# A change to a kernel

A Trainium2 kernel in raw Bass. Each change is traced through the code before it is run; then its result is given, and at the end why.

## The inputs

From the reference program:

~~~python
kernel_name = 'mk_xattn_ffn_d2_seqx_r8_094b08'
~~~

The reference program's inputs, by name, type and shape:

~~~text
x: float32 [4, 512, 128]
ctx_1024: float32 [4, 154, 128]
mask_BxSxS2_if1: int32 [4, 512, 154]
L0_xattn_W_Q: float32 [128, 1024]
L0_xattn_W_K: float32 [128, 1024]
L0_xattn_W_V: float32 [128, 1024]
L0_xattn_W_O: float32 [1024, 128]
L0_xattn_ln_gamma: float32 [128]
L0_xattn_ln_beta: float32 [128]
L0_ffn_sim_matrix: float32 [128, 16]
L0_ffn_gates: float32 [16]
L0_ffn_q_proj: float32 [16, 128, 64]
L0_ffn_k_proj: float32 [16, 128, 64]
L0_ffn_v_proj: float32 [16, 128, 64]
L0_ffn_o_proj: float32 [16, 64, 128]
L1_xattn_W0: float32 [128, 128]
L1_xattn_b0: float32 [128]
L1_xattn_W1: float32 [128, 128]
L1_xattn_b1: float32 [128]
L1_xattn_W2: float32 [128, 128]
L1_xattn_b2: float32 [128]
L1_xattn_W3: float32 [128, 128]
L1_xattn_b3: float32 [128]
L1_ffn_Wr: float32 [8, 128]
L1_ffn_br: float32 [8]
L1_ffn_W1: float32 [8, 512, 128]
L1_ffn_b1: float32 [8, 512]
L1_ffn_W2: float32 [8, 128, 512]
L1_ffn_b2: float32 [8, 128]
L1_ffn_gamma: float32 [128]
L1_ffn_beta: float32 [128]
~~~

## The kernel

This version passes the check below. Parts that the changes do not touch are left out, as marked.

~~~python
from contextlib import ExitStack
import numpy as np
import concourse.bass as bass
from concourse import mybir
ALU = mybir.AluOpType
ACT = mybir.ActivationFunctionType
AX = mybir.AxisListType
F32 = mybir.dt.float32
F32R = mybir.dt.float32r
BF16 = mybir.dt.bfloat16
I32 = mybir.dt.int32
B, S, D, SK = 4, 512, 128, 154
P = 128
NT = S // P
KT = 32
KP = P + KT
TAIL = SK - P
H0, DK0 = 16, 64
NE = 16
DH = 64
H1, DK1 = 16, 8
NG = 4
NX, F = 8, 512
FC = F // P
VZP = P + DK1
VTP = P + 4 * DK1
LN_EPS = 1e-5
NEG = -1e9
HUGE = 1e30
MAGIC = 1597463007.0
SCALE1 = float(DK1) ** -0.5
def constants():
# ... lines 33 to 38 left out
    after = i[None, :] > i[:, None]
# ... lines 40 to 49 left out
    pick = np.tile(np.eye(NE, dtype=np.float32), (3, 1))
    pick8 = np.tile(np.eye(NX, dtype=np.float32), (3, 1))
# ... lines 52 to 62 left out
DVE_STEPS, FIRST_STEPS, LAST_STEPS, POOL_STEPS = 137, 15, 24, 4
class Signal:
    def __init__(self, sem, per_batch):
        self.sem, self.per_batch = sem, per_batch
    def after(self, b, k):
        assert 1 <= k <= self.per_batch
        return b * self.per_batch + k
def program(nc, a, out):
    ctx = ExitStack()
    with ctx:
        def sb(name, shape, dt=F32):
            return ctx.enter_context(nc.sbuf_tensor(name, shape, dt))
        def sem(name):
            return ctx.enter_context(nc.semaphore(name))
        def sig(name, per_batch):
            return Signal(sem(name), per_batch)
        duo = [ctx.enter_context(nc.psum_tensor(f"duo{n}", [P, 2, 512], F32)) for n in range(4)]
        bank = [duo[n // 2][:, n % 2] for n in range(8)]
# ... lines 81 to 85 left out
        ones_b = sb("ones_b", [P, P], BF16)
# ... lines 87 to 100 left out
        w_att = sb("w_att", [P, 4, D])
        b_att = sb("b_att", [P, 4])
        bq = sb("bq", [P, 1])
# ... lines 104 to 128 left out
        hT = sb("hT", [P, S])
# ... lines 130 to 152 left out
        def arena(*specs):
            with ExitStack() as own:
                return [own.enter_context(nc.sbuf_tensor(n, sh, dt)) for n, sh, dt in specs]
# ... lines 156 to 179 left out
        ks_t, qm, q_hi, q_lo, pm, mx = arena(
            ("ks_t", [P, NG, P], F32R), ("qm", [P, S], F32),
            ("q_hi", [P, S], F32R), ("q_lo", [P, S], F32R), ("pm", [P, 4, S], F32), ("mx", [P, NT, H1], F32))
        kv_f, k_hi, k_lo = y_rows[:].rearrange("p t c -> p (t c)")[:, 0:KP], hT_hi[:, 0:KP], hT_lo[:, 0:KP]
        _, qf, rz = arena(("folded_keys", [P, 2 * H0 * KP], F32), ("qf", [P, S], F32), ("rz", [P, S], F32))
        _, g_f = arena(("first_scores", [P, 2 * H0 * KP + (NG + 10) * S], F32), ("g_f", [P, 6, 3 * KP], F32))
        _, ks, qs, nm, mask_i, maskT_i, mz, mz_T = arena(
            ("gated_buffers", [P, 16 * S], F32), ("ks", [P, NG, 4, KP], F32R), ("qs", [P, NG, S], F32R),
            ("nm", [P, NT, NG, 32], F32), ("mask_i", [P, NT, SK], I32), ("maskT_i", [P, 2, S], I32),
            ("mz", [P, NT, SK], BF16), ("mz_T", [P, 2, S], BF16))
# ... lines 190 to 230 left out
        mask_padded, fixed_ready = sig("mask_padded", 1), sig("fixed_ready", 3)
        krep_psum, ks_ready, kst_ready, v8_psum, v8_stored = (
            sig("krep_psum", 4), sig("ks_ready", 4), sig("kst_ready", 1), sig("v8_psum", 1), sig("v8_stored", 1))
        q_psum, qf_ready, count_psum, q_masked, q_hi_ready, q_lo_ready = (
            sig("q_psum", 1), sig("qf_ready", 1), sig("count_psum", 1), sig("q_masked", 1), sig("q_hi_ready", 1),
            sig("q_lo_ready", 1))
        qrep_psum, qs_ready, smax_psum, smax_used = (
            sig("qrep_psum", 4), sig("qs_ready", 4), sig("smax_psum", 16), sig("smax_used", 16))
        nm_ready, nmT_psum, nm_stored = sig("nm_ready", 1), sig("nmT_psum", 1), sig("nm_stored", NG)
        st_psum, pm_ready, pm_used = sig("st_psum", 20), sig("pm_ready", 20), sig("pm_used", 20)
        pv_normed = sig("pv_normed", 1)
        item_psum, item_stored = sig("item_psum", NX + NX * FC), sig("item_stored", NX + NX * FC)
        hid_used, ex_added = sig("hid_used", NX * FC), sig("ex_added", NX)
        b2_psum, acc_begun, back4_psum = sig("b2_psum", 1), sig("acc_begun", 1), sig("back4_psum", 1)
        POOL_HEADS = [12, 13, 14, 15]
        DVE_HEADS = [h for h in range(H0) if h not in POOL_HEADS]
        MIXED = [0, 1, 12, 2, 3, 13, 4, 5, 14, 6, 7, 15, 8, 9, 10, 11]
        EARLY_MAX = 4
        FRONT_BANK = [5, 1, 2]
        U_BANK = [2, 1, 3, 2, 1]
        FOLD_HEADS = [0, 1, 8, 9]
        S_BANK, PT_BANK = [1, 2, 3, 1], [0, 2, 3, 0]
        BC_BANK = [0, 1] * (NE // 2) + [0, 2] * (NE // 4)
        KREP_BANK = [2, 0, 1, 3]
        ST_TILES = [(0, None), (1, None)] + [(h // 4, h % 4) for h in range(8)] + \
            [(2, None), (3, None)] + [(h // 4, h % 4) for h in range(8, H1)]
        v8_bank = bank[7][:, 2 * P:4 * P]
        v_bank = bank[0][:, 0:NT * DH].rearrange("p (i d) -> p i d", d=DH)
        vzt_own = vz_t[:].rearrange("p (g c) -> p g c", c=VTP)
        def weight_item(e):
            return (FC + 1) * e
        def hidden_item(c):
            return c + c // FC + 1
        def rwT_bank(n, rows_):
            return bank[n].bitcast(BF16)[0:rows_, 0:S]
        def apart(eng):
            eng.sem_inc(passed, 1)
        def one(table, e, n=P):
            return table[:, e:e + 1].to_broadcast([table.shape[0], n])
        def g_main(t, h, k):
            return t[:, h * P:(h + k) * P].rearrange("p (h c) -> p h c", c=P)
        def g_tail(t, h, k):
            at = H0 * P + h * KT
            return t[:, at:at + k * KT].rearrange("p (h c) -> p h c", c=KT)
        def rows(t):
            return t.rearrange("p (t c) -> p t c", c=D)
        block = ctx.enter_context(nc.Block())
        @block.sync
        def _(sp):
            def load_x(b):
                sp.dma_start(x_in[:], a["x"][b].rearrange("(t p) c -> p t c", p=P)).then_inc(x_loaded.sem, 16)
            def load_ctx(b):
                sp.dma_start(ctx_T[:, 0:SK], a["ctx_T"][b]).then_inc(ctx_loaded.sem, 16)
            def load_masks(b):
                sp.dma_start(mask_i[:], a["mask"][b].rearrange("(t p) k -> p t k", p=P)).then_inc(mask_loaded.sem, 16)
                sp.dma_start(maskT_i[:, 0, :], a["mask_T"][b][0:P, :]).then_inc(mask_loaded.sem, 16)
                for j in range(4):
                    sp.dma_start(maskT_i[32 * j:32 * j + TAIL, 1, :], a["mask_T"][b][P:SK, :]).then_inc(
                        mask_loaded.sem, 16)
            sp.dma_start(mats[:], a["c_mats"]).then_inc(mats_loaded, 16)
# ... lines 291 to 298 left out
            for dst, src in ((sim[:], a["sim"]), (gate[:], a["gates"].partition_broadcast(P)),
# ... lines 300 to 302 left out
                             (ln1[:, 1], a["beta1"].partition_broadcast(P)),
                             (w_att[:], a["w_att"]), (b_att[:], a["b_att"]), (w_r[:], a["w_r"]),
                             (b_r[:], a["b_r"].partition_broadcast(P)), (b1[:], a["b1"]),
                             (bo_rows[:], a["b3"].partition_broadcast(P)),
# ... lines 307 to 317 left out
            def batch(b, more):
                sp.wait_ge(mask_padded.sem, mask_padded.after(b, 1))
                apart(sp)
                load_masks(b)
                if more:
                    sp.wait_ge(h_ready.sem, h_ready.after(b, 4))
                    apart(sp)
                    load_x(b + 1)
                    sp.wait_ge(v8_stored.sem, v8_stored.after(b, 1))
                    sp.wait_ge(k_full.sem, k_full.after(b, 1))
                    apart(sp)
                    load_ctx(b + 1)
            def store(b):
                sp.wait_ge(out_ready.sem, out_ready.after(b, 1))
                apart(sp)
                sp.dma_start(out[b].rearrange("(t p) c -> p t c", p=P), x4_rows[:]).then_inc(out_stored.sem, 16)
                sp.wait_ge(out_stored.sem, out_stored.after(b, 16))
                apart(sp)
# ... lines 336 to 345 left out
        def _(pool):
            pool.memset(ctx_T[:, SK:KP], 0.0).then_inc(pads_zeroed, 1)
            def batch(b):
                steps = [0]
                def link(ins):
                    steps[0] += 1
                    ins.then_inc(pool_step.sem, 1)
                    pool.wait_ge(pool_step.sem, pool_step.after(b, steps[0]))
                pool.wait_ge(h1_ready.sem, h1_ready.after(b, 4))
                pool.tensor_tensor(x_in[:], x_in[:], ln0[:, 1].unsqueeze(1).to_broadcast([P, NT, D]), ALU.add).then_inc(
# ... lines 356 to 390 left out
                apart(pool)
                pool.tensor_copy(ks[96:P], maxrow[96:P].unsqueeze(1).to_broadcast([32, NG, 4, KP])).then_inc(
                    fixed_ready.sem, 1)
                pool.wait_ge(fixed_ready.sem, fixed_ready.after(b, 3))
                pool.wait_ge(mask_loaded.sem, mask_loaded.after(b, 96))
                apart(pool)
                pool.tensor_scalar(mz[:], mask_i[:], 0.0, None, ALU.is_equal).then_inc(mz_ready.sem, 1)
                pool.tensor_scalar(mz_T[:], maskT_i[:], 0.0, None, ALU.is_equal).then_inc(mz_ready.sem, 1)
                pool.wait_ge(h_ready.sem, h_ready.after(b, 8))
                pool.tensor_tensor(x_rows[:], x_rows[:], bo_rows[:].unsqueeze(1).to_broadcast([P, NT, D]),
                                   ALU.add).then_inc(x_rows_biased.sem, 1)
                assert steps[0] == POOL_STEPS
            def last_beta(b):
                pool.wait_ge(h_ready.sem, h_ready.after(b, 12))
                pool.tensor_tensor(x4_rows[:], x4_rows[:], ln1[:, 1].unsqueeze(1).to_broadcast([P, NT, D]),
                                   ALU.add).then_inc(x4_biased.sem, 1)
            def low_keys(b):
                for n in range(6):
                    k = min(3, H0 - 3 * n)
                    pool.wait_ge(g_stored.sem, g_stored.after(b, n + 1))
                    src = g_f[:, n, 0:KP * k].rearrange("p (h c) -> p h c", c=KP)
                    pool.tensor_tensor(g_main(g_lo, 3 * n, k), src[:, :, 0:P], g_main(g_hi, 3 * n, k), ALU.subtract)
                    pool.tensor_tensor(g_tail(g_lo, 3 * n, k), src[:, :, P:KP], g_tail(g_hi, 3 * n, k),
                                       ALU.subtract).then_inc(g_lo_ready.sem, 1)
# ... lines 415 to 430 left out
        def _(act):
            def store_folds(n0, n1):
                for n in range(n0, n1):
                    act.wait_ge(fold_ready, n + 1)
                    dst, scale = (mq, DK0 ** -0.5) if n < 4 else (mo, 1.0)
                    h = FOLD_HEADS[n % 4]
                    act.activation(dst[:, h:h + 7:2], bank[n].rearrange("p (h c) -> p h c", c=D), ACT.Copy,
                                   scale=scale).then_inc(fold_stored, 1)
            def round_w1():
                act.wait_ge(experts_loaded, 16)
                for n in range(4):
                    w = bass.ts(n, NX * F // 4)
                    act.activation(w1_hi[:, w], w1_raw[:, w], ACT.Copy).then_inc(w1_rounded, 1)
            def expert_items(b, c0, c1):
                for c in range(c0, c1):
                    e, j = divmod(c, FC)
                    if j == 0:
# ... lines 448 to 450 left out
                        act.activation(rw_b[:, e % 3], bank[4 + weight_item(e) % 2], ACT.Copy).then_inc(
                            item_stored.sem, 1)
                    act.wait_ge(item_psum.sem, item_psum.after(b, hidden_item(c) + 1))
                    if c >= 3:
                        act.wait_ge(hid_used.sem, hid_used.after(b, c - 2))
                    act.activation(hid[:, c % 3], bank[4 + hidden_item(c) % 2], ACT.Relu, bias=b1[:, c:c + 1]).then_inc(
                        item_stored.sem, 1)
            def store_h1T(b):
                act.wait_ge(h1T_psum.sem, h1T_psum.after(b, 1))
                act.activation(hT_hi[:], bank[4], ACT.Copy).then_inc(h1T_hi_ready.sem, 1)
            def store_keys(b, *jobs):
                for n in jobs:
                    k = min(3, H0 - 3 * n)
                    act.wait_ge(g_psum.sem, g_psum.after(b, n + 1))
                    src = bank[FRONT_BANK[n % 3]][:, 0:KP * k]
                    own = src.rearrange("p (h c) -> p h c", c=KP)
                    act.activation(g_main(g_hi, 3 * n, k), own[:, :, 0:P], ACT.Copy)
                    act.activation(g_tail(g_hi, 3 * n, k), own[:, :, P:KP], ACT.Copy)
                    act.activation(g_f[:, n, 0:KP * k], src, ACT.Copy).then_inc(g_stored.sem, 1)
            def store_scores(b, t0, t1):
                for t in range(t0, t1):
                    act.wait_ge(sc_psum.sem, sc_psum.after(b, t + 1))
                    act.activation(sc[:, t], bank[FRONT_BANK[t % 3]], ACT.Copy).then_inc(sc_stored.sem, 1)
            def store_values(b, n0, n1):
                for n in range(n0, n1):
                    act.wait_ge(u_psum.sem, u_psum.after(b, n + 1))
                    dst = u_main[:, 4 * n:4 * n + 4] if n < 4 else u_tail[:]
                    act.activation(dst.rearrange("p h c -> p (h c)"), bank[U_BANK[n]], ACT.Copy).then_inc(u_stored.sem, 1)
            def batch(b, behind=True, more=True):
                def items(c0, c1):
                    if behind:
                        expert_items(b - 1, c0, c1)
                items(0, 2)
                store_values(b, 2, 5)
                items(2, 4)
                for n, h in enumerate(MIXED):
                    if h in POOL_HEADS:
                        act.wait_ge(less_pool.sem, less_pool.after(b, NG + POOL_HEADS.index(h) + 1))
                    else:
                        act.wait_ge(less_dve.sem, less_dve.after(b, DVE_HEADS.index(h) + 1))
                    act.activation(sc[:, NG + h], sc[:, NG + h], ACT.Exp).then_inc(exp_ready.sem, 1)
                    if n in (3, 8, 13):
                        items(4 + n // 5, 5 + n // 5)
                items(7, 8)
                for g in range(NG):
                    act.wait_ge(less_pool.sem, less_pool.after(b, g + 1))
                    act.activation(sc[:, g], sc[:, g], ACT.Exp).then_inc(exp_ready.sem, 1)
                items(8, 10)
                act.wait_ge(o_psum.sem, o_psum.after(b, 1))
                act.activation(oT[:], bank[0], ACT.Copy).then_inc(oT_stored.sem, 1)
                if behind:
                    items(10, 20)
                else:
                    round_w1()
                act.wait_ge(h_ready.sem, h_ready.after(b, 4))
                for t in range(NT):
                    act.activation(y_rows[:, t], h_rows[:, t], ACT.Square, accum_out=square_sums[:, t:t + 1]).then_inc(
                        squares_summed.sem, 1)
                act.wait_ge(hT_psum.sem, hT_psum.after(b, 1))
                act.activation(hT[:], bank[0], ACT.Copy).then_inc(hT_full.sem, 1)
                items(20, 24)
                act.wait_ge(gate_arg.sem, gate_arg.after(b, 1))
                act.activation(gated[:], gated[:], ACT.Exp).then_inc(gate_exp.sem, 1)
                items(24, 25)
                act.wait_ge(rwT_psum.sem, rwT_psum.after(b, 1))
                act.activation(rwT[:], rwT_bank(2, 3 * NE), ACT.Copy).then_inc(rwT_stored.sem, 1)
                items(25, 26)
                act.wait_ge(rh_used.sem, rh_used.after(b, NE))
                act.activation(q_T[:], bank[2][0:DH], ACT.Copy)
                act.activation(k_T[:], bank[2][DH:P], ACT.Copy)
                act.activation(v_T[:], bank[3][0:DH], ACT.Copy).then_inc(qkv_stored.sem, 1)
                act.wait_ge(v_psum.sem, v_psum.after(b, 1))
                act.activation(v_dup[:, :, 0], v_bank, ACT.Copy)
                act.activation(v_dup[:, :, 1], v_bank, ACT.Copy).then_inc(v_stored.sem, 1)
                items(26, 27)
                for i in range(NT):
                    n = P * (i + 1)
                    act.wait_ge(s_max.sem, s_max.after(b, i + 1))
                    act.activation(pa[:, i, 0:n], bank[S_BANK[i]][:, 0:n], ACT.Exp, bias=col[:, 0, i:i + 1],
                                   scale=DH ** -0.5, accum_out=col[:, 1, i:i + 1]).then_inc(p_exp.sem, 1)
                items(27, 28)
                for i in range(NT):
                    act.wait_ge(pT_psum.sem, pT_psum.after(b, i + 1))
# ... lines 534 to 538 left out
                act.wait_ge(v8_psum.sem, v8_psum.after(b, 1))
                act.activation(kv_f, bank[7][:, 0:KP], ACT.Identity, bias=b_att[:, 1:2]).then_inc(k_full.sem, 1)
                act.wait_ge(k_full.sem, k_full.after(b, 1))
                act.activation(k_hi, kv_f, ACT.Copy).then_inc(k_hi_ready.sem, 1)
                if not behind:
                    act.wait_ge(vz_loaded, 32)
                act.activation(vz[:].rearrange("p (h c) -> p h c", c=VZP)[:, :, 0:DK1],
                               v8_bank[:, 0:P].rearrange("p (h d) -> p h d", d=DK1), ACT.Copy)
                for j in range(4):
                    q = slice(32 * j, 32 * j + 32)
                    ins = act.activation(vzt_own[q, :, DK1 * j:DK1 * j + DK1],
                                         v8_bank[q, P:2 * P].rearrange("p (g c) -> p g c", g=NG)[
                                             :, :, DK1 * j:DK1 * j + DK1], ACT.Copy)
                ins.then_inc(v8_stored.sem, 1)
                act.wait_ge(o_psum.sem, o_psum.after(b, 2))
                act.activation(oT[:], bank[3], ACT.Copy).then_inc(oT_stored.sem, 1)
                items(28, 31)
                act.wait_ge(hT_psum.sem, hT_psum.after(b, 2))
                act.activation(hT[:], bank[3], ACT.Copy).then_inc(hT_full.sem, 1)
                act.wait_ge(q_psum.sem, q_psum.after(b, 1))
                act.activation(qf[:], bank[1], ACT.Identity, bias=bq[:], scale=SCALE1).then_inc(qf_ready.sem, 1)
                act.wait_ge(ks_ready.sem, ks_ready.after(b, 4))
                act.wait_ge(fixed_ready.sem, fixed_ready.after(b, 3))
                act.activation(ks_t[:].rearrange("p g (j k) -> p g j k", j=4), ks[:, :, :, P:KP], ACT.Copy).then_inc(
                    kst_ready.sem, 1)
                act.wait_ge(q_masked.sem, q_masked.after(b, 1))
                act.activation(q_hi[:], qm[:], ACT.Copy).then_inc(q_hi_ready.sem, 1)
                items(31, 32)
                for g in range(NG):
                    act.wait_ge(qrep_psum.sem, qrep_psum.after(b, g + 1))
                    act.activation(qs[0:96, g], bank[g][0:96], ACT.Copy).then_inc(qs_ready.sem, 1)
                act.wait_ge(nmT_psum.sem, nmT_psum.after(b, 1))
                for g in range(NG):
                    act.activation(qs[96:104, g], bank[0][32 * g:32 * g + 8], ACT.Copy).then_inc(nm_stored.sem, 1)
                for t in range(NG + H1):
                    act.wait_ge(st_psum.sem, st_psum.after(b, t + 1))
# ... lines 575 to 583 left out
                act.wait_ge(hT_psum.sem, hT_psum.after(b, 3))
                act.activation(hT[:], bank[0], ACT.Copy).then_inc(hT_full.sem, 1)
                act.activation(h4_hi[:], bank[0], ACT.Copy).then_inc(h4T_hi_ready.sem, 1)
                if more:
# ... lines 588 to 605 left out
            act.wait_ge(direct_loaded, 16 * 15)
            act.activation(gate[:], gate[:], ACT.Exp, scale=-1.0).then_inc(gate_ready, 1)
            store_folds(4, 8)
            store_values(0, 0, 2)
# ... lines 610 to 615 left out
        def _(pe):
            def folds(n0, n1):
                for n in range(n0, n1):
                    for i in range(4):
                        h = FOLD_HEADS[n % 4] + 2 * i
                        q = slice(DK0 * (h % 2), DK0 * (h % 2) + DK0)
                        l, r = (wk_T, wq_T) if n < 4 else (wv_T, wo_n)
                        mm = pe.matmul(bank[n][:, bass.ts(i, P)], l[q, h // 2], r[q, h // 2], start=True, stop=True)
                    mm.then_inc(fold_ready, 1)
            def turn_in(h, dst, done=hT_psum):
                for i in range(NT):
                    mm = pe.transpose(dst[:, bass.ts(i, P)], h[:, i], ident)
                mm.then_inc(done.sem, 1)
            def turn_back(src, dst, done):
                for i in range(NT):
                    mm = pe.transpose(dst[:, bass.ts(i, P)], src[:, bass.ts(i, P)], ident)
                mm.then_inc(done.sem, 1)
            def split3(dst, hi, lo, m_hi, m_lo):
                pe.matmul(dst, hi, m_hi, start=True, stop=False)
                pe.matmul(dst, hi, m_lo, start=False, stop=False)
                return pe.matmul(dst, lo, m_hi, start=False, stop=True)
            def logits(dst, w, n):
                for i in range(NT):
                    mm = pe.matmul(dst[:, n * i:n * i + n], hT[:, bass.ts(i, P)], w, start=True, stop=True)
                mm.then_inc(logit_psum.sem, 1)
            def turn_weights(b, k, n, dst_rw):
                pe.wait_ge(rw_ready.sem, rw_ready.after(b, k))
                apart(pe)
                for i in range(NT):
                    mm = pe.transpose(dst_rw[:, bass.ts(i, P)], rw_parts[:, i, 0:3 * n], ident_b[:])
                mm.then_inc(rwT_psum.sem, 1)
            def expert_weights(b, e):
                i = weight_item(e)
                if i >= 2:
                    pe.wait_ge(item_stored.sem, item_stored.after(b, i - 1))
                pe.matmul(bank[4 + i % 2], one(pick8, e), rw4T[:], start=True, stop=True).then_inc(item_psum.sem, 1)
            def layer1(b, c):
                if c % FC == 0:
                    expert_weights(b, c // FC)
                i = hidden_item(c)
                if i >= 2:
                    pe.wait_ge(item_stored.sem, item_stored.after(b, i - 1))
                w = bass.ts(c, P)
                split3(bank[4 + i % 2], w1_hi[:, w], w1_lo[:, w], h4_hi[:], h4_lo[:]).then_inc(item_psum.sem, 1)
            def layer2(b, c):
                e, j = divmod(c, FC)
                if j == 0 and e >= 2:
                    pe.wait_ge(ex_added.sem, ex_added.after(b, e - 1))
                pe.wait_ge(item_stored.sem, item_stored.after(b, hidden_item(c) + 1))
                pe.matmul(bank[6 + e % 2], w2[:, c], hid[:, c % 3], start=(j == 0), stop=(j == FC - 1)).then_inc(
                    hid_used.sem, 1)
            def expert_steps(b, c0, c1):
                for half in range(int(2 * c0), int(2 * c1)):
                    c = half // 2
                    if half % 2 == 0:
                        layer2(b, c)
                    elif c + 2 < NX * FC:
                        layer1(b, c + 2)
            def turn_h1(b):
                pe.wait_ge(h1_ready.sem, h1_ready.after(b, 4))
                turn_in(h_rows, bank[4], h1T_psum)
            def folded_keys(b, *jobs):
                for n in jobs:
                    if n == 0:
                        pe.wait_ge(ctx_loaded.sem, ctx_loaded.after(b, 16))
                    if n >= 3:
                        pe.wait_ge(g_stored.sem, g_stored.after(b, n - 2))
                    for i in range(min(3, H0 - 3 * n)):
                        mm = pe.matmul(bank[FRONT_BANK[n % 3]][:, KP * i:KP * i + KP], mq[:, 3 * n + i], ctx_T[:],
                                       start=True, stop=True)
                    mm.then_inc(g_psum.sem, 1)
            def scores(b, t0, t1):
                for t in range(t0, t1):
                    if t == 0:
                        pe.wait_ge(h1T_lo_ready.sem, h1T_lo_ready.after(b, 1))
                    if t < NG:
                        pe.wait_ge(g_lo_ready.sem, g_lo_ready.after(b, (4 * t + 3) // 3 + 1))
                        pe.wait_ge(g_stored.sem, g_stored.after(b, min(6, t + 4)))
                    if t >= 3:
                        pe.wait_ge(sc_stored.sem, sc_stored.after(b, t - 2))
                    at = H0 * P + t * P if t < NG else (t - NG) * P
                    hi, lo = (g[:, at:at + P] for g in (g_hi, g_lo))
                    split3(bank[FRONT_BANK[t % 3]], hi, lo, hT_hi[:], hT_lo[:]).then_inc(sc_psum.sem, 1)
# ... lines 699 to 716 left out
            def turn_tails(b, n):
                pe.wait_ge(tail_max.sem, tail_max.after(b, n))
                pe.matmul(bank[0], (perm64, perm32)[n - 1], top_t[:], start=True, stop=True).then_inc(tail_turned.sem, 1)
            def batch(b, behind=True, more=True):
                def steps(c0, c1):
                    if behind:
                        expert_steps(b - 1, c0, c1)
# ... lines 724 to 755 left out
                def spread(table, n):
                    pe.matmul(bank[BC_BANK[n]], table, rwT[:], start=True, stop=True).then_inc(bc_psum.sem, 1)
                def spread_pair(n):
                    m = NE + n
                    pe.matmul(bank[BC_BANK[m]][0:DH], one(pick, 2 * n, DH), rwT[:], start=True, stop=True)
                    pe.matmul(bank[BC_BANK[m]][DH:P], one(pick, 2 * n + 1, DH), rwT[:], start=True,
                              stop=True).then_inc(bc_psum.sem, 1)
# ... lines 763 to 778 left out
                for i in range(NT):
# ... lines 780 to 782 left out
                    pe.matmul(dst[:, 0:P * (i + 1)], q_T[:, bass.ts(i, P)], k_T[:, 0:P * (i + 1)], start=True,
                              stop=False)
                    pe.matmul(dst[:, bass.ts(i, P)], ident_b[:], causal_b[:], start=False, stop=True).then_inc(
                        s_psum.sem, 1)
                pe.wait_ge(v_stored.sem, v_stored.after(b, 1))
# ... lines 788 to 801 left out
                spread_pair(1)
                if behind:
                    pe.wait_ge(ex_added.sem, ex_added.after(b - 1, 6))
                pe.matmul(bank[7][:, 0:KP], w_att[:, 1], ctx_T[:], start=True, stop=True)
                pe.matmul(v8_bank[:, 0:P], ctx_T[:, 0:P], w_att[:, 2], start=True, stop=True)
                for j in range(4):
                    mm = pe.matmul(v8_bank[32 * j:32 * j + 32, P:2 * P], ctx_T[:, P:KP], w_att[:, 2], start=True,
                                   stop=True, tile_position=(0, 32 * j))
                mm.then_inc(v8_psum.sem, 1)
                for n in range(NE // 2):
# ... lines 812 to 817 left out
                    if n + 2 < NE // 2:
                        spread_pair(n + 2)
                steps(26, 26.5)
                pe.wait_ge(oT_stored.sem, oT_stored.after(b, 2))
                turn_back(oT, bank[1], back_psum)
                pe.wait_ge(v8_stored.sem, v8_stored.after(b, 1))
                steps(26.5, 29.5)
                def keys(g):
                    q = slice(32 * g, 32 * g + 32)
                    dst = bank[KREP_BANK[g]][:, 0:KP]
                    pe.matmul(dst, rep[q, 0], k_hi[q], start=True, stop=False)
                    pe.matmul(dst, rep[q, 1], k_lo[q], start=False, stop=True).then_inc(krep_psum.sem, 1)
                pe.wait_ge(k_lo_ready.sem, k_lo_ready.after(b, 1))
                keys(0)
                keys(1)
                pe.wait_ge(h_ready.sem, h_ready.after(b, 8))
                turn_in(h_rows, bank[3])
                keys(2)
                pe.wait_ge(hT_full.sem, hT_full.after(b, 2))
                keys(3)
                pe.wait_ge(ks_ready.sem, ks_ready.after(b, 3))
                pe.matmul(bank[1], w_att[:, 0], hT[:], start=True, stop=True).then_inc(q_psum.sem, 1)
                pe.wait_ge(mz_ready.sem, mz_ready.after(b, 2))
                pe.matmul(bank[2], ones_b[:], mz_T[:, 0], start=True, stop=False)
                pe.matmul(bank[2], ones_b[0:32], mz_T[0:32, 1], start=False, stop=True).then_inc(count_psum.sem, 1)
                steps(29.5, 30)
                pe.wait_ge(q_lo_ready.sem, q_lo_ready.after(b, 1))
                pe.wait_ge(v8_stored.sem, v8_stored.after(b, 1))
                for g in range(NG):
                    q = slice(32 * g, 32 * g + 32)
                    pe.matmul(bank[g], rep[q, 2], q_hi[q], start=True, stop=False)
                    pe.matmul(bank[g], rep[q, 3], q_lo[q], start=False, stop=True).then_inc(qrep_psum.sem, 1)
                steps(30, 31)
                pe.wait_ge(qs_ready.sem, qs_ready.after(b, 4))
                for i in range(NT):
                    for g in range(NG):
                        n = NG * i + g
                        if n >= 2:
                            pe.wait_ge(smax_used.sem, smax_used.after(b, n - 1))
                        for w in range(2):
                            dst = duo[n % 2][:, w, 0:2 * SK].rearrange("p (j k) -> p j k", j=2)
                            pe.matmul(dst, qs[0:96, g, bass.ts(i, P)], ks[0:96, g, 2 * w:2 * w + 2, 0:SK], start=True,
                                      stop=False)
                            mm = pe.matmul(dst, neg_b[:], mz[:, i].unsqueeze(1).to_broadcast([P, 2, SK]),
                                           start=False, stop=True)
                        mm.then_inc(smax_psum.sem, 1)
                        if n == 7:
                            steps(31, 32)
                pe.wait_ge(fixed_ready.sem, fixed_ready.after(b, 3))
                pe.wait_ge(nm_ready.sem, nm_ready.after(b, 1))
                for i in range(NT):
                    mm = pe.transpose(bank[0][:, bass.ts(i, P)], nm[:, i].rearrange("p g c -> p (g c)"), ident)
                mm.then_inc(nmT_psum.sem, 1)
                def scores_T(t):
                    g, j = ST_TILES[t]
                    pe.wait_ge(nm_stored.sem, nm_stored.after(b, g + 1))
                    if t >= 2:
                        pe.wait_ge(pm_ready.sem, pm_ready.after(b, t - 1))
                    keys = ks_t[:, g] if j is None else ks[:, g, j, 0:P]
                    pe.matmul(bank[4 + t % 2], keys, qs[:, g], start=True, stop=False)
                    pe.matmul(bank[4 + t % 2], neg_b[:], mz_T[:, int(j is None)], start=False, stop=True).then_inc(
                        st_psum.sem, 1)
                scores_T(0)
                scores_T(1)
                if behind:
                    pe.wait_ge(ex_added.sem, ex_added.after(b - 1, NX - 1))
                for t, (g, j) in enumerate(ST_TILES):
# ... lines 885 to 888 left out
                    if t + 2 < NG + H1:
                        scores_T(t + 2)
                    if t == 4 and behind:
                        pe.wait_ge(ex_added.sem, ex_added.after(b - 1, NX))
                        turn_back(acc, bank[1], back4_psum)
# ... lines 894 to 897 left out
                for i in range(NT):
                    mm = pe.matmul(bank[3][:, bass.ts(i, D)], qf[:, bass.ts(i, P)], w_att[:, 3], start=True, stop=True)
                mm.then_inc(back_psum.sem, 1)
                if more:
# ... lines 902 to 935 left out
            pe.matmul(bank[6][:, 0:NE], ones_f, sim_sq, start=True, stop=True).then_inc(set_pe, 1)
            pe.matmul(bank[7][:, 0:D], b_att[:, 2:3].to_broadcast([P, P]), w_att[:, 3], start=True, stop=True).then_inc(
                set_pe, 1)
            scores(0, 8, NG + H0)
# ... lines 940 to 962 left out
        def _(dve):
            def rsqrt(v, y, t, u, link):
                link(dve.tensor_scalar(t.bitcast(I32), v.bitcast(I32), 1, None, ALU.arith_shift_right))
                link(dve.tensor_scalar(y.bitcast(I32), t.bitcast(I32), -1.0, MAGIC, ALU.mult, ALU.add))
                for _ in range(3):
                    link(dve.scalar_tensor_tensor(t, y, -0.5, v, ALU.mult, ALU.mult))
                    link(dve.tensor_tensor(u, t, y, ALU.mult))
                    link(dve.scalar_tensor_tensor(y, u, 1.5, y, ALU.add, ALU.mult))
            done = [0]
            def set_link(ins):
                done[0] += 1
                ins.then_inc(set_step, 1)
                dve.wait_ge(set_step, done[0])
            def tables():
                dve.memset(ones_b[:], 1.0)
                dve.memset(ones_f, 1.0)
                dve.wait_ge(mats_loaded, 16)
                dve.tensor_copy(ident_b[:], ident)
                dve.tensor_scalar(causal_b[:], after_, -HUGE, None, ALU.mult)
                dve.tensor_scalar(neg_b[:], ident, NEG, None, ALU.mult)
                dve.wait_ge(tables_loaded, 16 * 6)
                dve.tensor_copy(rep[:], rep_raw)
                dve.tensor_copy(pick[:], pick_raw)
                dve.tensor_copy(pick8[:], pick8_raw)
                dve.tensor_copy(maxrow[96:P], maxrow_raw).then_inc(tables_done, 1)
            def split_b2():
                dve.wait_ge(direct_loaded, 16 * 15)
                dve.tensor_scalar(bq[:], b_att[:, 0:1], SCALE1, None, ALU.mult)
                set_link(dve.tensor_copy(b2_parts[:, 0], b2))
                set_link(dve.tensor_tensor(b2_rest[:, 0], b2, b2_parts[:, 0], ALU.subtract))
                set_link(dve.tensor_copy(b2_parts[:, 1], b2_rest[:, 0]))
                set_link(dve.tensor_tensor(b2_rest[:, 1], b2_rest[:, 0], b2_parts[:, 1], ALU.subtract))
                dve.tensor_copy(b2_parts[:, 2], b2_rest[:, 1])
                dve.tensor_tensor(sim_sq, sim[:], sim[:], ALU.mult).then_inc(set_ready, 1)
            def norms_and_gates():
                dve.wait_ge(set_pe, 2)
                dve.tensor_tensor(bo_rows[:], bank[7][:, 0:D], bo_rows[:], ALU.add)
                set_link(dve.tensor_scalar(sim_ss, bank[6][:, 0:NE], 1e-24, None, ALU.max))
                rsqrt(sim_ss, sim_r, sim_t, sim_u, set_link)
                dve.tensor_tensor(sim_n[:], sim[:], sim_r, ALU.mult)
                dve.wait_ge(gate_ready, 1)
                set_link(dve.tensor_scalar(gate[:], gate[:], 1.0, None, ALU.add))
                dve.reciprocal(gate[:], gate[:]).then_inc(set_dve, 1)
            def over_tokens(v, n):
                return v.unsqueeze(2).to_broadcast([P, NT, n])
            def over_tiles(v, n):
                return v.unsqueeze(1).to_broadcast([P, NT, n])
            def moments(src, link):
                for t in range(NT):
                    ins = dve.bn_stats(stats[:, t], src[:, t])
                link(ins)
                apart(dve)
                for t in range(NT):
                    ins = dve.bn_aggr(mv[:, t], stats[:, t])
                link(ins)
                link(dve.tensor_scalar(nv[:], mv[:, :, 1], LN_EPS, None, ALU.add))
                rsqrt(nv[:], ny[:], nt_[:], nu[:], link)
            def normalise(src, dst, link, ready, value):
                moments(src, link)
                for t in range(NT):
                    dve.tensor_scalar(dst[:, t], src[:, t], mv[:, t, 0:1], ny[:, t:t + 1], ALU.subtract,
                                      ALU.mult).then_inc(ready.sem, 1)
                dve.wait_ge(ready.sem, value)
            def post_norm(y, gamma, rest, dst, link):
                moments(y, link)
                for t in range(NT):
                    ins = dve.scalar_tensor_tensor(y[:, t], y[:, t], mv[:, t, 0:1], gamma, ALU.subtract, ALU.mult)
                link(ins)
                for t in range(NT):
                    ins = dve.scalar_tensor_tensor(dst[:, t], y[:, t], ny[:, t:t + 1], rest[:, t], ALU.mult, ALU.add)
                return ins
            def first_chain(b, done):
                count = [done]
                def link(ins):
                    count[0] += 1
                    ins.then_inc(first_step.sem, 1)
                    dve.wait_ge(first_step.sem, first_step.after(b, count[0]))
                return link, count
            def first_norm(b):
                link, count = first_chain(b, 0)
                dve.wait_ge(x_loaded.sem, x_loaded.after(b, 16))
                normalise(x_in, h_rows, link, h1_ready, h1_ready.after(b, 4))
                assert count[0] == FIRST_STEPS - 1, count
            def split_h1(b):
                dve.wait_ge(h1T_hi_ready.sem, h1T_hi_ready.after(b, 1))
                dve.tensor_tensor(hT_lo[:], bank[4], hT_hi[:], ALU.subtract).then_inc(h1T_lo_ready.sem, 1)
            def over_sc(dst, t, n, op):
                return dve.tensor_reduce(dst, sc[:, t:t + n].rearrange("p t q -> p q t"), AX.X, op)
            def early_maxima(b):
                link, count = first_chain(b, FIRST_STEPS - 1)
                dve.wait_ge(sc_stored.sem, sc_stored.after(b, NG))
                over_sc(top_t[:], 0, NG, ALU.max).then_inc(tail_max.sem, 1)
                dve.wait_ge(sc_stored.sem, sc_stored.after(b, NG + EARLY_MAX))
                link(over_sc(top_m[:], NG, EARLY_MAX, ALU.max))
                assert count[0] == FIRST_STEPS, count
            def turned_tails(b, n):
                dve.wait_ge(tail_turned.sem, tail_turned.after(b, n))
                dve.wait_ge(tail_max.sem, tail_max.after(b, n))
                dve.tensor_tensor(top_t[:], top_t[:], bank[0], ALU.max).then_inc(
                    (tail_max if n == 1 else top_t_ready).sem, 1)
            def add_expert(b, e):
                if e == 0:
                    dve.wait_ge(acc_begun.sem, acc_begun.after(b, 1))
                dve.wait_ge(item_stored.sem, item_stored.after(b, weight_item(e) + 1))
                dve.wait_ge(hid_used.sem, hid_used.after(b, FC * (e + 1)))
                dve.tensor_tensor(rw_b[:, e % 3], bank[6 + e % 2], rw_b[:, e % 3], ALU.mult).then_inc(last_step.sem, 1)
                dve.wait_ge(last_step.sem, last_step.after(b, e + 1))
                dve.tensor_tensor(acc[:], acc[:], rw_b[:, e % 3], ALU.add).then_inc(ex_added.sem, 1)
                dve.wait_ge(ex_added.sem, ex_added.after(b, e + 1))
            def last_norm(b):
                count = [NX]
                def link(ins):
                    count[0] += 1
                    ins.then_inc(last_step.sem, 1)
                    dve.wait_ge(last_step.sem, last_step.after(b, count[0]))
                dve.wait_ge(back4_psum.sem, back4_psum.after(b, 1))
                link(dve.tensor_tensor(y_rows[:], rows(bank[1]), h4_rows[:], ALU.add))
                dve.wait_ge(x4_biased.sem, x4_biased.after(b, 1))
                post_norm(y_rows, ln1[:, 0], x4_rows, x4_rows, link).then_inc(out_ready.sem, 1)
                assert count[0] == LAST_STEPS, count
            def batch(b, behind=True, more=True):
                steps = [0]
                def link(ins):
                    steps[0] += 1
                    ins.then_inc(dve_step.sem, 1)
                    dve.wait_ge(dve_step.sem, dve_step.after(b, steps[0]))
                def add_experts(*experts):
                    if behind:
                        for e in experts:
                            add_expert(b - 1, e)
                def first_best(src, n, best, sel):
                    link(dve.tensor_reduce(best, src, AX.X, ALU.max))
                    link(dve.tensor_tensor(eq[:, :, 0:n], src, over_tokens(best, n), ALU.is_equal))
                    link(dve.tensor_tensor(pr[:, :, 0:n], eq[:, :, 0:n], first[:, :, 0:n], ALU.mult))
                    link(dve.tensor_reduce(col[:, 3], pr[:, :, 0:n], AX.X, ALU.max))
                    link(dve.tensor_tensor(sel, pr[:, :, 0:n], over_tokens(col[:, 3], n), ALU.is_equal))
                def best_two(n):
                    v, v2 = lg[:, :, 0:n], lg2[:, :, 0:n]
                    first_best(v, n, top[:, 0], s1[:, :, 0:n])
                    link(dve.scalar_tensor_tensor(v2, s1[:, :, 0:n], -HUGE, v, ALU.mult, ALU.add))
                    first_best(v2, n, top[:, 1], s2[:, :, 0:n])
                def split_weights(n):
                    w, rest = rw[:, :, 0:n], [rw_rest[:, k, :, 0:n] for k in range(2)]
                    part_of = [rw_parts[:, :, n * k:n * k + n] for k in range(3)]
                    link(dve.tensor_copy(part_of[0], w))
                    link(dve.tensor_tensor(rest[0], w, part_of[0], ALU.subtract))
                    link(dve.tensor_copy(part_of[1], rest[0]))
                    link(dve.tensor_tensor(rest[1], rest[0], part_of[1], ALU.subtract))
                    dve.tensor_copy(part_of[2], rest[1]).then_inc(rw_ready.sem, 1)
# ... lines 1112 to 1167 left out
                def weigh(m, src):
                    dve.wait_ge(bc_psum.sem, bc_psum.after(b, m + 1))
                    if m >= 3:
                        dve.wait_ge(rh_used.sem, rh_used.after(b, m - 2))
                    dve.tensor_tensor(rh[:, m % 3], src, bank[BC_BANK[m]], ALU.mult).then_inc(rh_ready.sem, 1)
                for e in range(NE):
                    weigh(e, hT[:])
                def row_max(i):
                    dve.wait_ge(s_psum.sem, s_psum.after(b, i + 1))
                    link(dve.tensor_reduce(col[:, 3, i:i + 1], bank[S_BANK[i]][:, 0:P * (i + 1)], AX.X, ALU.max))
                    dve.tensor_scalar(col[:, 0, i:i + 1], col[:, 3, i:i + 1], -(DH ** -0.5), None, ALU.mult).then_inc(
                        s_max.sem, 1)
                def row_norm(i):
                    dve.wait_ge(p_exp.sem, p_exp.after(b, i + 1))
                    link(dve.reciprocal(col[:, 2, i:i + 1], col[:, 1, i:i + 1]))
                    n = P * (i + 1)
                    dve.tensor_scalar(pa[:, i, 0:n], pa[:, i, 0:n], col[:, 2, i:i + 1], None, ALU.mult).then_inc(
                        p_norm.sem, 1)
# ... lines 1186 to 1192 left out
                for n in range(NE // 2):
                    weigh(NE + n, a_T[:])
                dve.wait_ge(k_hi_ready.sem, k_hi_ready.after(b, 1))
                dve.tensor_tensor(k_lo, kv_f, k_hi, ALU.subtract).then_inc(k_lo_ready.sem, 1)
                dve.wait_ge(back_psum.sem, back_psum.after(b, 2))
                link(dve.tensor_tensor(x_rows[:], x_rows[:], rows(bank[1]), ALU.add))
                normalise(x_rows, h_rows, link, h_ready, h_ready.after(b, 8))
                for g in range(NG):
                    dve.wait_ge(krep_psum.sem, krep_psum.after(b, g + 1))
                    src = bank[KREP_BANK[g]][0:96, 0:KP]
                    dve.tensor_tensor(ks[0:96, g], src.unsqueeze(1).to_broadcast([96, 4, KP]),
                                      band[0:96].unsqueeze(2).to_broadcast([96, 4, KP]), ALU.mult).then_inc(
                                          ks_ready.sem, 1)
                dve.wait_ge(qf_ready.sem, qf_ready.after(b, 1))
                dve.wait_ge(count_psum.sem, count_psum.after(b, 1))
                dve.scalar_tensor_tensor(qm[:], bank[2], KP - 0.5, qf[:], ALU.is_lt, ALU.mult).then_inc(q_masked.sem, 1)
                dve.wait_ge(q_hi_ready.sem, q_hi_ready.after(b, 1))
                dve.tensor_tensor(q_lo[:], qm[:], q_hi[:], ALU.subtract).then_inc(q_lo_ready.sem, 1)
                add_experts(6)
                for n in range(NT * NG):
                    i, g = divmod(n, NG)
                    dve.wait_ge(smax_psum.sem, smax_psum.after(b, n + 1))
                    dve.tensor_reduce(mx[:, i, 4 * g:4 * g + 4].rearrange("p (w j) -> p w j", w=2),
                                      duo[n % 2][:, :, 0:2 * SK].rearrange("p w (j k) -> p w j k", j=2),
                                      AX.X, ALU.max).then_inc(smax_used.sem, 1)
                dve.wait_ge(smax_used.sem, smax_used.after(b, NT * NG))
                dve.wait_ge(fixed_ready.sem, fixed_ready.after(b, 3))
                m4 = mx[:].rearrange("p t (g j) -> p t g j", g=NG)
                link(dve.tensor_scalar(nm[:].bitcast(F32R)[:, :, :, 0:4], m4, -1.0, None, ALU.mult))
                dve.scalar_tensor_tensor(nm[:, :, :, 4:8], m4, -1.0, nm[:, :, :, 0:4], ALU.mult,
                                         ALU.subtract).then_inc(nm_ready.sem, 1)
                add_experts(7)
                if behind:
                    last_norm(b - 1)
                dve.wait_ge(pm_used.sem, pm_used.after(b, (NG + H1) // 2))
                link(dve.reciprocal(rz[0:64], bank[6][64:P]))
                dve.tensor_tensor(qf[0:64], bank[6][0:64], rz[0:64], ALU.mult)
                if more:
                    first_norm(b + 1)
                dve.wait_ge(pm_used.sem, pm_used.after(b, NG + H1))
                link(dve.reciprocal(rz[64:P], bank[7][0:64]))
                dve.tensor_tensor(qf[64:P], bank[7][64:P], rz[64:P], ALU.mult).then_inc(pv_normed.sem, 1)
                if more:
                    split_h1(b + 1)
                if behind:
                    dve.wait_ge(out_stored.sem, out_stored.after(b - 1, 16))
                dve.wait_ge(x_rows_biased.sem, x_rows_biased.after(b, 1))
# ... lines 1240 to 1260 left out
                split_weights(NX)
                assert steps[0] == DVE_STEPS, steps
            tables()
            first_norm(0)
# ... lines 1265 to 1276 left out
_SHAPES = ["x", "ctx_T", "mask", "mask_T", "wq_T", "wk_T", "wv_T", "wo", "gamma0", "beta0", "sim", "gates", "q_proj",
           "k_proj", "v_proj", "o_proj", "w_att", "b_att", "w_r", "b_r", "w1", "b1", "w2", "b2", "gamma1", "beta1"]
def kernel(x, ctx_1024, mask_BxSxS2_if1, L0_xattn_W_Q, L0_xattn_W_K, L0_xattn_W_V, L0_xattn_W_O, L0_xattn_ln_gamma,
# ... lines 1280 to 1304 left out
    for name, value in arrays.items():
        value = np.ascontiguousarray(value)
        sent[f"in_{name}"] = value
        aps[name] = nc.dram_tensor(f"in_{name}", value.shape, mybir.dt.from_np(value.dtype),
                                   kind="ExternalInput").ap()
    out = nc.dram_tensor("out", (B, S, D), F32, kind="ExternalOutput").ap()
# ... lines 1311 to 1314 left out
~~~

## The check

Each version is built for the chip and then run in the instruction-level simulator with its race detector on. The run must end, and the outputs must be finite and agree with the reference within bounds. A version can fail by a data race, a semaphore race, a deadlock, NaN or inf, wrong values, a read of memory that it has not written, or a refusal by the build. The simulator fills memory that was never written with NaN and refuses most reads of bytes that still belong to an earlier tile.

## Change 1, to the kernel above

~~~diff
--- before.py
+++ after.py
@@ -252,6 +252,7 @@
         S_BANK, PT_BANK = [1, 2, 3, 1], [0, 2, 3, 0]
         BC_BANK = [0, 1] * (NE // 2) + [0, 2] * (NE // 4)
         KREP_BANK = [2, 0, 1, 3]
+        SMAX_DUO = [2, 0, 1]
         ST_TILES = [(0, None), (1, None)] + [(h // 4, h % 4) for h in range(8)] + \
             [(2, None), (3, None)] + [(h // 4, h % 4) for h in range(8, H1)]
         v8_bank = bank[7][:, 2 * P:4 * P]
@@ -499,7 +500,7 @@
                 act.wait_ge(o_psum.sem, o_psum.after(b, 1))
                 act.activation(oT[:], bank[0], ACT.Copy).then_inc(oT_stored.sem, 1)
                 if behind:
-                    items(10, 20)
+                    items(10, 19)
                 else:
                     round_w1()
                 act.wait_ge(h_ready.sem, h_ready.after(b, 4))
@@ -508,7 +509,7 @@
                         squares_summed.sem, 1)
                 act.wait_ge(hT_psum.sem, hT_psum.after(b, 1))
                 act.activation(hT[:], bank[0], ACT.Copy).then_inc(hT_full.sem, 1)
-                items(20, 24)
+                items(19, 24)
                 act.wait_ge(gate_arg.sem, gate_arg.after(b, 1))
                 act.activation(gated[:], gated[:], ACT.Exp).then_inc(gate_exp.sem, 1)
                 items(24, 25)
@@ -552,11 +553,12 @@
                 ins.then_inc(v8_stored.sem, 1)
                 act.wait_ge(o_psum.sem, o_psum.after(b, 2))
                 act.activation(oT[:], bank[3], ACT.Copy).then_inc(oT_stored.sem, 1)
-                items(28, 31)
+                items(28, 30)
                 act.wait_ge(hT_psum.sem, hT_psum.after(b, 2))
                 act.activation(hT[:], bank[3], ACT.Copy).then_inc(hT_full.sem, 1)
+                items(30, 31)
                 act.wait_ge(q_psum.sem, q_psum.after(b, 1))
-                act.activation(qf[:], bank[1], ACT.Identity, bias=bq[:], scale=SCALE1).then_inc(qf_ready.sem, 1)
+                act.activation(qf[:], bank[2], ACT.Identity, bias=bq[:], scale=SCALE1).then_inc(qf_ready.sem, 1)
                 act.wait_ge(ks_ready.sem, ks_ready.after(b, 4))
                 act.wait_ge(fixed_ready.sem, fixed_ready.after(b, 3))
                 act.activation(ks_t[:].rearrange("p g (j k) -> p g j k", j=4), ks[:, :, :, P:KP], ACT.Copy).then_inc(
@@ -835,11 +837,12 @@
                 keys(2)
                 pe.wait_ge(hT_full.sem, hT_full.after(b, 2))
                 keys(3)
-                pe.wait_ge(ks_ready.sem, ks_ready.after(b, 3))
-                pe.matmul(bank[1], w_att[:, 0], hT[:], start=True, stop=True).then_inc(q_psum.sem, 1)
+                pe.wait_ge(ks_ready.sem, ks_ready.after(b, 1))
+                pe.matmul(bank[2], w_att[:, 0], hT[:], start=True, stop=True).then_inc(q_psum.sem, 1)
                 pe.wait_ge(mz_ready.sem, mz_ready.after(b, 2))
-                pe.matmul(bank[2], ones_b[:], mz_T[:, 0], start=True, stop=False)
-                pe.matmul(bank[2], ones_b[0:32], mz_T[0:32, 1], start=False, stop=True).then_inc(count_psum.sem, 1)
+                pe.wait_ge(ks_ready.sem, ks_ready.after(b, 2))
+                pe.matmul(bank[0], ones_b[:], mz_T[:, 0], start=True, stop=False)
+                pe.matmul(bank[0], ones_b[0:32], mz_T[0:32, 1], start=False, stop=True).then_inc(count_psum.sem, 1)
                 steps(29.5, 30)
                 pe.wait_ge(q_lo_ready.sem, q_lo_ready.after(b, 1))
                 pe.wait_ge(v8_stored.sem, v8_stored.after(b, 1))
@@ -847,21 +850,25 @@
                     q = slice(32 * g, 32 * g + 32)
                     pe.matmul(bank[g], rep[q, 2], q_hi[q], start=True, stop=False)
                     pe.matmul(bank[g], rep[q, 3], q_lo[q], start=False, stop=True).then_inc(qrep_psum.sem, 1)
-                steps(30, 31)
-                pe.wait_ge(qs_ready.sem, qs_ready.after(b, 4))
                 for i in range(NT):
                     for g in range(NG):
                         n = NG * i + g
-                        if n >= 2:
-                            pe.wait_ge(smax_used.sem, smax_used.after(b, n - 1))
+                        if n == 0 and behind:
+                            pe.wait_ge(item_stored.sem, item_stored.after(b - 1, NX + NX * FC))
+                        if n < 3:
+                            pe.wait_ge(qs_ready.sem, qs_ready.after(b, (1, 2, 4)[n]))
+                        if n >= 3:
+                            pe.wait_ge(smax_used.sem, smax_used.after(b, n - 2))
                         for w in range(2):
-                            dst = duo[n % 2][:, w, 0:2 * SK].rearrange("p (j k) -> p j k", j=2)
+                            dst = duo[SMAX_DUO[n % 3]][:, w, 0:2 * SK].rearrange("p (j k) -> p j k", j=2)
                             pe.matmul(dst, qs[0:96, g, bass.ts(i, P)], ks[0:96, g, 2 * w:2 * w + 2, 0:SK], start=True,
                                       stop=False)
                             mm = pe.matmul(dst, neg_b[:], mz[:, i].unsqueeze(1).to_broadcast([P, 2, SK]),
                                            start=False, stop=True)
                         mm.then_inc(smax_psum.sem, 1)
-                        if n == 7:
+                        if n == 4:
+                            steps(30, 31)
+                        if n == 9:
                             steps(31, 32)
                 pe.wait_ge(fixed_ready.sem, fixed_ready.after(b, 3))
                 pe.wait_ge(nm_ready.sem, nm_ready.after(b, 1))
@@ -1205,7 +1212,7 @@
                                           ks_ready.sem, 1)
                 dve.wait_ge(qf_ready.sem, qf_ready.after(b, 1))
                 dve.wait_ge(count_psum.sem, count_psum.after(b, 1))
-                dve.scalar_tensor_tensor(qm[:], bank[2], KP - 0.5, qf[:], ALU.is_lt, ALU.mult).then_inc(q_masked.sem, 1)
+                dve.scalar_tensor_tensor(qm[:], bank[0], KP - 0.5, qf[:], ALU.is_lt, ALU.mult).then_inc(q_masked.sem, 1)
                 dve.wait_ge(q_hi_ready.sem, q_hi_ready.after(b, 1))
                 dve.tensor_tensor(q_lo[:], qm[:], q_hi[:], ALU.subtract).then_inc(q_lo_ready.sem, 1)
                 add_experts(6)
@@ -1213,7 +1220,7 @@
                     i, g = divmod(n, NG)
                     dve.wait_ge(smax_psum.sem, smax_psum.after(b, n + 1))
                     dve.tensor_reduce(mx[:, i, 4 * g:4 * g + 4].rearrange("p (w j) -> p w j", w=2),
-                                      duo[n % 2][:, :, 0:2 * SK].rearrange("p w (j k) -> p w j k", j=2),
+                                      duo[SMAX_DUO[n % 3]][:, :, 0:2 * SK].rearrange("p w (j k) -> p w j k", j=2),
                                       AX.X, ALU.max).then_inc(smax_used.sem, 1)
                 dve.wait_ge(smax_used.sem, smax_used.after(b, NT * NG))
                 dve.wait_ge(fixed_ready.sem, fixed_ready.after(b, 3))
~~~

### Trace

1. The diff, in order.
 - New table `SMAX_DUO = [2, 0, 1]`.
 - ACT: hidden item c=19 moves from before `h_ready.after(b, 4)` to after the first `hT` copy.
 - ACT: item c=30 moves from before the second `hT` copy to after it; `qf` reads `bank[2]` instead of `bank[1]`.
 - PE: the q matmul goes to `bank[2]` after `ks_ready` 1 (was bank 1, after 3); the count goes to `bank[0]` after `ks_ready` 2 (was bank 2).
 - PE: the smax loop rotates over three duos. New waits are `item_stored` (b-1, 40) and `qs_ready` 1, 2, 4; `smax_used` becomes n-2 from n=3. `steps(30, 31)` moves to n=4 and `steps(31, 32)` from n=7 to n=9.
 - DVE: the count is read from `bank[0]`, and the reduces read `duo[SMAX_DUO[n % 3]]`.

2. Does q in bank 2 overwrite something unread? `KREP_BANK = [2, 0, 1, 3]` puts keys(0) in bank 2. Its only reader is the DVE product for g=0, which increments `ks_ready` to 1. PE waits for 1, so the q write follows that read. Keys(1) is in bank 0, read for g=1 with increment 2, and the count waits for 2. Earlier DVE reads of banks 0 and 2 by `weigh` precede `k_lo_ready`, on which keys(0) waited.

3. The old wait for 3 also protected something. Which accesses lose it? Keys(2) in bank 1 is read at increment 3. The next writer of bank 1 is qrep g=1, behind `q_lo_ready`. DVE issues `q_lo` after all four `ks` products, and VectorE is a strict FIFO. Keys(3) in bank 3 is likewise read before `q_lo`. Bank 3's earlier content, the turned h, was read by ACT before `hT_full` 2, which keys(3) awaits.

4. `qf` can now be written while DVE still produces `ks` for g=1..3. Do the bytes overlap? In its arena, `qf` starts at 2·16·160·4 = 20480 and ends at 22528. `ks` starts at 16·512·4 = 32768. They are disjoint. PE's read of `hT` for q still follows `hT_full`. Between increments 1 and 3 DVE touches only `ks`, `band` and the krep banks, so no other write becomes unordered by the earlier start.

5. Are the readers of q and count finished before qrep overwrites banks 0 and 2? DVE waits `qf_ready` (ACT has read bank 2) and `count_psum`, reads bank 0 into `qm`, then waits `q_hi_ready` and makes `q_lo`. PE waits `q_lo_ready` before any qrep. Both banks are free. One DVE input is PSUM and the other is SBUF `qf`, which is legal.

6. First trips of smax. n=0 uses duo 2, that is banks 4 and 5, reading `qs` g=0: `qs_ready` 1 covers it. n=1 uses banks 0 and 1 and `qs` g=1: `qs_ready` 2 means ACT copied banks 0 and 1. n=2 uses banks 2 and 3: `qs_ready` 4 covers both and g=2. n=3 is g=3, already covered, and returns to duo 2 with `smax_used` 1, the reduce of n=0. Middle n=8: duo 1, last used by n=5, waits for 6. Last n=15: duo 2, last used by n=12, waits for 13. DVE uses the same index expression, and its wait is n+1.

7. Are banks 4 and 5 free at n=0? With `behind`, the expert items own them. The total is 8+32 = 40; c=31 is item 39 in bank 5 and c=30 is item 38 in bank 4. PE waits for 40, after both Relu reads. DVE reads only banks 6, 7 in `add_expert`. For b=0, bank 4 held h1T (read by ACT and by DVE before `h1T_lo_ready`) and then fold 4, and bank 5 held front results and then fold 5, copied by ACT, as fold 4 was; `qs_ready` and `q_lo_ready` come from later places in both FIFO queues.

8. Can the wait for 40 hang? ACT's `items(31, 32)` precedes the qs copies. It needs item 39 on PE: layer1(31) is half 59, in `steps(29.5, 30)`, before qrep. That layer1 waits `item_stored` 38, which is c=29. ACT also needs `hid_used` 29, from layer2(28), in `steps(26.5, 29.5)`. Every producer precedes its waiter. The wait closes without a cycle.

9. Moved item c=30. Before `turn_in(h_rows, bank[3])`, PE's halves 53..58 include layer2(29), needing `item_stored` 38 (c=29), and layer1(30), needing 37 (c=28). Both remain in `items(28, 30)`. ACT then takes `hT`, then c=30, whose psum was issued at half 57 and whose `hid_used` 28 came from layer2(27). There is no circle.

10. Late steps: `steps(30, 31)` at n=4 runs only layer2(30), since layer1(32) does not exist; it needs item 39, already stored. `steps(31, 32)` at n=9 runs layer2(31). DVE's `add_experts(6)` needs `hid_used` 28, already met; `add_experts(7)` follows the loop. Does the next round's unguarded write of hid[0] (c<3) meet layer2(30)? ACT goes through `nmT_psum`, issued after these steps on PE, before reaching it. MATMULs complete in program order.

11. After the loop, the nm transpose to bank 0 waits `nm_ready`, which follows `smax_used` 16. `scores_T(0)` and `scores_T(1)` write banks 4 and 5, just used by n=15, but `nm_stored` follows that same chain. The reads of duo 2 are finished. Each bank receives 308 fp32 columns of 512, with `start=True` first.

12. Moved item c=19. If PE, before turning h into bank 0, ran layer2(19), or layer1(20) (hidden item 26, needing `item_stored` 25, which is c=19), ACT would wait for `hT_psum` while PE waited for c=19. A DVE `add_experts(4)` before the first h would need layer2(19) too. Those PE and DVE lines are left out, so the margin cannot be counted. Order inside ACT stays 18, 19, 20, and no value or slot changes.

13. Weighing: all printed bank, slot and semaphore chains close. The riskiest new access is the n=0 write into banks 4 and 5, closed by `item_stored.after(b - 1, NX + NX * FC)`. What is left is the deadlock possibility at c=19, resting on unprinted lines. The forecast is that the version passes.

Verdict before the run: it passes the check (chance of passing: 84 in 100).

### Result

The version passed the check.

## Why change 1 passed

A near version failed with a data race:

~~~text
PsumBankConflict: PSUM bank conflict (core 0): PE WRITE(duo0) and the earlier Activation READ(duo0) both use PSUM bank 1, partitions 0-31, and nothing orders them: the earlier instruction is Activation instruction #113 and engine PE is only synchronized with Activation instructions through #112.
Prior Instruction I-686 : ACT Activation wait:S[qrep_psum]>=2 out=[dt.float32r@qs_set+512:[[2048, 96], [1, 512]]] in=[dt.float32@duo0_set+512:[[1024, 96], [1, 512]], 0, 1, 0] func=ActivationFunctionType.Copy  update:S[qs_ready]++1
[cut]
~~~

From that version to this one:

~~~diff
--- before.py
+++ after.py
@@ -253,4 +253,5 @@
         BC_BANK = [0, 1] * (NE // 2) + [0, 2] * (NE // 4)
         KREP_BANK = [2, 0, 1, 3]
+        SMAX_DUO = [2, 0, 1]
         ST_TILES = [(0, None), (1, None)] + [(h // 4, h % 4) for h in range(8)] + \
             [(2, None), (3, None)] + [(h // 4, h % 4) for h in range(8, H1)]
@@ -853,14 +854,12 @@
                     for g in range(NG):
                         n = NG * i + g
-                        if n < NG:
-                            pe.wait_ge(qs_ready.sem, qs_ready.after(b, g + 1))
-                        if n == 1:
-                            pe.wait_ge(qs_ready.sem, qs_ready.after(b, 4))
-                        if n == 2 and behind:
+                        if n == 0 and behind:
                             pe.wait_ge(item_stored.sem, item_stored.after(b - 1, NX + NX * FC))
+                        if n < 3:
+                            pe.wait_ge(qs_ready.sem, qs_ready.after(b, (1, 2, 4)[n]))
                         if n >= 3:
                             pe.wait_ge(smax_used.sem, smax_used.after(b, n - 2))
                         for w in range(2):
-                            dst = duo[n % 3][:, w, 0:2 * SK].rearrange("p (j k) -> p j k", j=2)
+                            dst = duo[SMAX_DUO[n % 3]][:, w, 0:2 * SK].rearrange("p (j k) -> p j k", j=2)
                             pe.matmul(dst, qs[0:96, g, bass.ts(i, P)], ks[0:96, g, 2 * w:2 * w + 2, 0:SK], start=True,
                                       stop=False)
@@ -1222,5 +1221,5 @@
                     dve.wait_ge(smax_psum.sem, smax_psum.after(b, n + 1))
                     dve.tensor_reduce(mx[:, i, 4 * g:4 * g + 4].rearrange("p (w j) -> p w j", w=2),
-                                      duo[n % 3][:, :, 0:2 * SK].rearrange("p w (j k) -> p w j k", j=2),
+                                      duo[SMAX_DUO[n % 3]][:, :, 0:2 * SK].rearrange("p w (j k) -> p w j k", j=2),
                                       AX.X, ALU.max).then_inc(smax_used.sem, 1)
                 dve.wait_ge(smax_used.sem, smax_used.after(b, NT * NG))
~~~

The place most easily broken is the first trips of the smax loop, where PE overwrites banks that ACT is still copying into `qs`. ACT copies `bank[g][0:96]` for g = 0 to 3, one `qs_ready` each. A duo covers two banks, so the first smax write to duo 0 or duo 1 must follow two copies.

In the near version n=0 used `duo[0]`, banks 0 and 1, behind `qs_ready.after(b, g + 1)`, which is 1. Only the bank 0 copy was ordered. The message shows the unordered pair: the PE write of duo0 in bank 1 against the ACT read that waits `S[qrep_psum]>=2`, the copy for g=1. Its wait for 4 came at n=1, too late.

Here `SMAX_DUO = [2, 0, 1]` sends n=0 to banks 4 and 5, which hold no qrep data. Duo 0 comes at n=1 behind 2, duo 1 at n=2 behind 4. Since duo 2 now comes first, the wait for the previous batch's expert items, `item_stored.after(b - 1, NX + NX * FC)`, moved from n=2 to n=0. From n=3, `smax_used.after(b, n - 2)` is the reduce of trip n-3, the same duo.

The deciding rule, one bank shared by two engines needs an ordering, is stated by the message and by the Trainium skill's PSUM page.

On a chip. No chip run of this version is shown, and a pass in the simulator leaves that open.

The trace in hindsight. The forecast was right. Step 6 decided it: it matched waits 1, 2, 4 to the banks each duo covers, exactly what the near version missed; step 7 closed banks 4 and 5.

Step 11 is loose: "`nm_stored` follows that same chain" holds through `smax_used` 16, `nm_ready`, `nmT_psum`.

Step 10's "item 39" is right only as the count `item_stored` 39: in step 7's numbering layer2(30) needs item 38, which is c=30.

Recounted: 8 + 32 = 40 items, c=30 and c=31 are items 38 and 39, and 2·154 = 308 columns fit 512.

Step 12 rested on left-out PE and DVE lines around c=19; the pass settles, in the simulator, that no deadlock arises there. Step 7's account of bank 5 at b=0 also leaned partly on unprinted lines.

To carry over. When a PSUM rotation groups two banks per trip, check that each trip's first write waits for the last reader of both banks, not just one, and that waits guarding a bank move with it when the rotation order changes.
